# A change to a kernel

A Trainium2 kernel in raw Bass. Each change is traced through the code before it is run; then its result is given, and at the end why.

## The inputs

The reference program's inputs, by name, type and shape:

~~~text
x: float32 [4, 512, 512]
ctx_2048: float32 [4, 512, 512]
mask_BxS2_bk0: bool [4, 512]
L0_attn_in_proj_w: float32 [2320, 512]
L0_attn_out_proj_w: float32 [512, 1024]
L0_attn_D: float32 [16]
L0_attn_dt_bias: float32 [16]
L0_attn_A_log: float32 [16]
L0_attn_bnorm_w: float32 [128]
L0_attn_cnorm_w: float32 [128]
L0_attn_ln_w: float32 [512]
L0_attn_ln_b: float32 [512]
L0_ffn_W_r: float32 [512, 1]
L0_ffn_b_r: float32 [1]
L0_ffn_W1: float32 [512, 2048]
L0_ffn_b1: float32 [2048]
L0_ffn_W2: float32 [2048, 512]
L0_ffn_b2: float32 [512]
L0_ffn_position_ids: int32 [4, 1024]
L0_ffn_cache_position: int32 [1024]
L1_attn_weight_qkv: float32 [768, 512]
L1_attn_weight_proj: float32 [512, 512]
L1_ffn_w1: float32 [1408, 512]
L1_ffn_w2: float32 [512, 1408]
L1_ffn_w3: float32 [1408, 512]
~~~

## The kernel

This version passes the check below. Parts that the changes do not touch are left out, as marked.

~~~python
from contextlib import ExitStack
import numpy as np
import concourse.bass as bass
from concourse import mybir
F32 = mybir.dt.float32
F32R = mybir.dt.float32r
BF16 = mybir.dt.bfloat16
F8 = mybir.dt.float8e4
U32 = mybir.dt.uint32
U8 = mybir.dt.uint8
ALU = mybir.AluOpType
ACT = mybir.ActivationFunctionType
AX = mybir.AxisListType
SIZE = {F32: 4, F32R: 4, BF16: 2, U8: 1, F8: 1}
P = 128
BATCH, SEQ, D = 4, 512, 512
NT = BATCH * SEQ // P
TPB = SEQ // P
KD = D // P
EPS = 1e-5
DI, DS, NH, HD = 1024, 128, 16, 64
DPROJ = 2 * DI + 2 * DS + NH
HG = 4
NG = NH // HG
# ... lines 25 to 28 left out
AH, AKV, AHD = 16, 4, 32
# ... lines 30 to 36 left out
ABS, QUARTERS = 8, 4
MAGIC = 1.5 * 2.0 ** 23
FP8_MAX = 448.0
HANDED_ON = {"squared": ("bc_squared", NT), "d_mean": ("bc_turned", NT), "e_mean": ("bcT_ready", NT),
             "f_mean": ("pair_done", NT), "e_centred": ("cb_ready", NT), "e_back": ("xs_ready", 2 * NT), "f_centred": ("sums_done", NT),
# ... lines 42 to 48 stand in the diff
    def __init__(self, engine, sig):
        self.engine, self.sig, self.seen = engine, sig, {}
    def wait_ge(self, name, count):
        if self.seen.get(name, 0) < count:
            self.engine.wait_ge(self.sig(name), count + HANDED_ON.get(name, (name, 0))[1])
            self.seen[name] = count
# ... lines 55 to 60 left out
class Banks:
    def __init__(self, banks, held):
        self.banks, self.held, self.now = banks, held, 0.0
        self.free = dict.fromkeys(range(len(banks)), 0.0)
        self.of, self.let_go = {}, {}
    def claim(self, w, key, name, count):
        at = min(self.free, key=self.free.get)
        if at in self.let_go:
            w.wait_ge(*self.let_go[at])
        self.let_go[at] = (name, count)
        self.of[key] = self.banks[at]
        long, after = self.held[key[0]]
        self.now += long
        self.free[at] = self.now + after
        return self.banks[at]
    def use(self, some):
        self.free = dict.fromkeys(some, self.now)
class Region:
    def __init__(self, nc, start, end):
        self.nc, self.at, self.end = nc, start, end
    def room(self, shape, dt):
        size = SIZE[dt]
        for extent in shape[1:]:
            size *= extent
        return -(-size // 32) * 32
    def one(self, name, shape, dt=F32):
        at, self.at = self.at, self.at + self.room(shape, dt)
        assert self.at <= self.end, (name, self.at, self.end)
        return self.nc.alloc_sbuf_tensor_at(name, list(shape), dt, offset=at)
    def ring(self, name, count, shape, dt=F32):
        return [self.one(f"{name}_{n}", shape, dt) for n in range(count)]
def decoder_kernel(nc, x_in, ctx_in, ctxT_in, mask_in, win_in, wout_in, d_in, dtb_in, alog_in, bw_in, cw_in,
                   lnw_in, lnb_in, wr_in, br_in, w1_in, b1_in, w2_in, b2_in, wqkv_in, wproj_in,
                   f1_in, f2_in, f3_in, out):
    with ExitStack() as top:
        signals = {}
        def sig(name):
            name = HANDED_ON.get(name, (name, 0))[0]
            if name not in signals:
                signals[name] = top.enter_context(nc.semaphore(name))
# ... lines 101 to 107 stand in the diff
            "e": (3.5, 2), "g": (0.8, 2), "h": (0.8, 3), "down": (2.4, 2)})
# ... lines 109 to 115 stand in the diff
        win_hi, win_lo = (ph.one(n, [P, KD, DPROJ], F32R) for n in ("win_hi", "win_lo"))
        win_end = ph.at
        wout_hi, wout_lo = (ph.one(n, [P, DI // P, D], F32R) for n in ("wout_hi", "wout_lo"))
# ... lines 119 to 140 stand in the diff
        y = ph.ring("y", 2, [P, DI])
        land_at.append(ph.at)
        yT_hi, yT_lo = ph.one("yT_hi", [P, DI], F32R), ph.one("yT_lo", [P, DI], F32R)
        off = ph.one("off", [P, 512])
        state = ph.one("state", [P, DI])
        land = [Region(nc, at, top_end).one(f"land_{n}", [P, KD * 512]) for n, at in enumerate(land_at)]
# ... lines 147 to 152 left out
        rounds = [lands[:n].count(lands[n]) for n in range(NP)]
# ... lines 154 to 159 stand in the diff
            return ap[:, a:b].unsqueeze(2).broadcast_to([P, b - a, HD])
# ... lines 161 to 169 left out
        route = rt.ring("route", BATCH, [P, 8, TPB])
# ... lines 171 to 184 left out
        fs, abs_sum = rt.one("fs", [P, 12]), rt.one("abs_sum", [P, 8])
# ... lines 186 to 190 left out
        ph = Region(nc, rt.at, qtmp_start)
# ... lines 192 to 195 left out
        before = ph.one("before", [P, P])
# ... lines 197 to 208 left out
        ph = Region(nc, rt.at, qtmp_start)
# ... lines 210 to 234 left out
        def spread(name, number, shape, dt=F32, parts=work):
            made = []
            for k in range(number):
                part = next(p for p in parts if p.end - p.at >= Region.room(p, shape, dt) or p is parts[-1])
# ... lines 239 to 248 left out
        at = spread("at", 1, [P, 3, BATCH * AH])[0]
# ... lines 250 to 274 left out
        PRODS, PVS, ADDS = [0], [0], [0]
# ... lines 276 to 291 left out
        def tensor_program(e):
            w = Waits(e, sig)
            def product(bank, pairs, start=True, stop=True):
                for n, (a, b) in enumerate(pairs):
                    made = e.matmul(bank, a, b, start=start and n == 0, stop=stop and n == len(pairs) - 1)
                return made
            def thrice(a_hi, a_lo, b_hi, b_lo):
                return [(a_hi, b_hi), (a_hi, b_lo), (a_lo, b_hi)]
            def turn(bank, src, n, idn):
                for k in range(n):
                    made = e.transpose(bank[:, k * P:(k + 1) * P], src[:, k * P:(k + 1) * P], idn[:])
                return made
            def turn_un(i):
# ... lines 305 to 307 left out
                turn(bank, un, KD, ident).then_inc(sig("u_turned"), 1)
            def project(i, n):
# ... lines 310 to 312 left out
                bank = banks.claim(w, (("proj0", "proj_x", "proj_x", "proj_z", "proj_z")[n], i, n), *let_go)
# ... lines 314 to 316 left out
                product(bank[:, 0:b - a], [pair for k in range(KD) for pair in thrice(
                    hi[:, k, :], lo[:, k, :], win_hi[:, k, a:b], win_lo[:, k, a:b])]).then_inc(sig("projected"), 1)
# ... lines 319 to 333 stand in the diff
                e.matmul(bank[:, 0:P], cb[:], cT[:], start=True, stop=True).then_inc(sig("pair_done"), 1)
# ... lines 335 to 348 stand in the diff
                oi, _ = order_of(m)
                bank = banks.claim(w, ("off", m, n), "off_scaled", 2 * oi + n + 1)
                w.wait_ge("bcT_ready", m + 1)
                w.wait_ge("state_ready", 2 * oi + 2)
                e.matmul(bank[:], cT[:], state[:, n * 512:(n + 1) * 512], start=True, stop=True).then_inc(
                    sig("off_done"), 1)
            def y_product(m, n):
                bank = banks.claim(w, ("y", m, n), "y_added", 2 * m + n + 1)
                w.wait_ge("xs_ready", 2 * m + 2)
                for j in range(NH // 2):
                    h = n * NH // 2 + j
                    w.wait_ge("w_ready", NG * m + h // HG + 1)
                    made = e.matmul(bank[:, j * HD:(j + 1) * HD], wgt[h // HG][:, h % HG, :],
                                    xs[m % 2][:, h * HD:(h + 1) * HD], start=True, stop=True)
                made.then_inc(sig("y_done"), 1)
            def state_product(m):
                if m % TPB == TPB - 1:
                    return
                _, si = order_of(m)
# ... lines 368 to 374 stand in the diff
                w.wait_ge("y_gated", 2 * k + n + 1)
                turn(bank, y[k % 2][:, n * 512:(n + 1) * 512], 4, ident).then_inc(sig("y_turned"), 1)
            def mix_out(k):
                bank = banks.claim(w, ("out", k), "x_mixed", k + 1)
# ... lines 379 to 386 left out
            project(0, 2)
# ... lines 388 to 393 stand in the diff
                if new:
                    project(i, 0)
                if mix:
                    turn_bc(m)
                    sums(m)
# ... lines 399 to 415 left out
                if mix:
                    y_product(m, 0)
                if new:
                    project(i, 3)
# ... lines 420 to 425 stand in the diff
                    y_product(m, 1)
                if old:
                    mix_out(k)
                if mix:
                    state_product(m)
            def turn_u(i):
                bank = banks.claim(w, ("u", i), "uT_hi", NT + i + 1)
                w.wait_ge("u_ready", NT + i + 1)
                turn(bank, b_u[i % 2], KD, ident).then_inc(sig("u_turned"), 1)
# ... lines 435 to 469 left out
            def spread_weights(n):
# ... lines 471 to 474 left out
                w.wait_ge("weighed", b + 1)
# ... lines 476 to 479 left out
            def positions(n):
# ... lines 481 to 483 left out
                bank = banks.claim(w, ("pos", b), "route_step", 7 * b + 6)
# ... lines 485 to 491 stand in the diff
                if c < TPB - 1:
                    return
                bank = banks.claim(w, ("rows", b), "gathered_lo", b + 1)
                w.wait_ge("picked", b + 1)
# ... lines 496 to 529 left out
            def ffn_up(f):
# ... lines 531 to 538 left out
                product(bank[:], pairs).then_inc(sig("up_done"), 1)
            def ffn_down(f):
                w.wait_ge("hT_lo", f + 1)
                w.wait_ge("half_lo_1", f + 1)
                for b in range(BATCH):
                    slots = slice(b * SLOTS, (b + 1) * SLOTS)
                    made = product(accs[b][:], thrice(hT_hi[f % 2][:, slots], hT_lo[f % 2][:, slots],
                                                      half_hi[1][f % 2][:], half_lo[1][f % 2][:]),
                                   start=f == 0, stop=f == KF - 1)
                made.then_inc(sig("down_done"), 1)
# ... lines 549 to 555 stand in the diff
                    ternary_total((0, 6, 13).index(f))
# ... lines 557 to 642 left out
        def vector_program(e):
            w, own = Waits(e, sig), Steps()
            def a_stats(g):
                b, first, end = groups[g]
# ... lines 647 to 672 left out
            def low_uT(i):
                w.wait_ge("uT_hi", i + 1)
                e.tensor_tensor(a_uT_lo[i % 2][:].rearrange("p k n -> p (k n)"), un[:],
                                a_uT_hi[i % 2][:].bitcast(F32).rearrange("p k n -> p (k n)"),
                                ALU.subtract).then_inc(sig("uT_lo"), 1)
            def low_piece(n):
                w.wait_ge("win_hi", n + 1)
                hi, lo, _, _ = todo[n]
                e.tensor_tensor(lo, piece_view(n), hi.bitcast(F32), ALU.subtract).then_inc(sig("win_lo"), 1)
            def dt_raw(i):
                bank = banks.of["proj0", i, 0]
# ... lines 684 to 701 stand in the diff
                bank = banks.of["bcT", m]
                w.wait_ge("bc_turned", m + 1)
# ... lines 704 to 707 left out
                e.tensor_copy(cb[:], bank[:, 0:P])
# ... lines 709 to 735 stand in the diff
                oi, _ = order_of(m)
                half = NH // 2
# ... lines 738 to 741 left out
                e.tensor_tensor(by_head(off[:]), by_head(banks.of["off", m, n][:]),
                                heads(ex[m % 2][:, 0, :], n * half, (n + 1) * half), ALU.mult).then_inc(
                    sig("off_scaled"), 1)
            def gate_y(m, n):
# ... lines 746 to 751 left out
                part = y[m % 2][:, cols]
# ... lines 753 to 755 left out
                e.tensor_tensor(part, part, zs[m % 2][:, cols], ALU.mult).then_inc(sig("y_gated"), 1)
            def gate_z(i, n):
                part = zs[i % 2][:, n * 512:(n + 1) * 512]
# ... lines 759 to 770 left out
            def add_state(m):
# ... lines 772 to 775 left out
                for n in range(2):
                    bank, part = banks.of["state", m, n], state[:, n * 512:(n + 1) * 512]
# ... lines 778 to 808 left out
# ... lines 809 to 821 stand in the diff
                if i + 1 < NT:
                    normal(i + 1)
                if mix:
                    turned_bc(m)
                if new:
                    dt_raw(i)
# ... lines 828 to 840 stand in the diff
                    low_yT(k, 0)
                if mix:
# ... lines 843 to 845 left out
                if mix:
                    weigh_pair(m, 2)
                    gate_y(m, 0)
                if new:
# ... lines 850 to 855 stand in the diff
                    gate_z(i, 1)
                if i == 1:
# ... lines 858 to 868 stand in the diff
                    add_mixed(k)
                if mix:
# ... lines 871 to 925 left out
                e.tensor_scalar(wc, wc, br[:], None, ALU.add).then_inc(sig("weighed"), 1)
# ... lines 927 to 972 left out
                e.tensor_tensor(gathered_lo[:, :, slots], banks.of["rows", b][:].rearrange("p (k s) -> p k s", k=KD),
                                gathered_hi[:, :, slots].bitcast(F32), ALU.subtract).then_inc(sig("gathered_lo"), 1)
# ... lines 975 to 1001 left out
                e.tensor_scalar(inv, inv, FP8_MAX, None, ALU.mult).then_inc(sig("scale_step"), 1)
            def memory_magic(b, n):
                part = wq[:, b].rearrange("p k n -> p (k n)")[:, n * 2 * SEQ:(n + 1) * 2 * SEQ]
# ... lines 1005 to 1288 left out
        def scalar_program(e):
            w = Waits(e, sig)
            def high_piece(n):
                w.wait_ge(f"land_{lands[n]}", 16 * (rounds[n] + 1))
                e.activation(todo[n][0], piece_view(n), ACT.Copy).then_inc(sig("win_hi"), 1)
            def scale_x(i):
# ... lines 1295 to 1297 left out
                e.activation(x[i][:], x[i][:], ACT.Identity, bias=a_rs[b % 2][:, 4, c:c + 1],
                             scale=a_rs[b % 2][:, 3, c:c + 1]).then_inc(sig("x_scaled"), 1)
            def high_uT(i):
# ... lines 1301 to 1303 left out
                e.activation(a_uT_hi[i % 2][:].rearrange("p k n -> p (k n)"), un[:], ACT.Copy).then_inc(sig("uT_hi"), 1)
# ... lines 1305 to 1321 stand in the diff
                w.wait_ge("dt_log", 3 * i + 2)
                e.activation(lg, lg, ACT.Ln, bias=1.0).then_inc(sig("dt_log"), 1)
            def keep_xs(i, n):
# ... lines 1325 to 1329 left out
                e.activation(xs[i % 2][:, n * 512:(n + 1) * 512], banks.of["proj_x", i, 1 + n][:], ACT.Copy).then_inc(
                    sig("xs_ready"), 1)
            def tanh_z(i, n):
                w.wait_ge("projected", 5 * i + 4 + n)
                if i >= 2:
                    w.wait_ge("y_gated", 2 * (i - 2) + 2)
                e.activation(zs[i % 2][:, n * 512:(n + 1) * 512], banks.of["proj_z", i, 3 + n][:], ACT.Tanh,
                             scale=0.5).then_inc(sig("z_tanh"), 1)
            def exp_sums(m):
                w.wait_ge("sums_done", m + 1)
                if m >= 2:
                    w.wait_ge("state_decayed", decay_count(m - 2))
                    w.wait_ge("off_scaled", 2 * off_count(m - 2))
# ... lines 1343 to 1348 stand in the diff
                    w.wait_ge("y_done", 2 * (m - 1) + q // 2 + 1)
                else:
                    w.wait_ge("win_lo", 5)
                w.wait_ge("decay_summed", G + 1)
                e.activation(wgt[q][:].rearrange("p a b -> p (a b)"), banks.of["decay", G][:], ACT.Exp).then_inc(
                    sig("decay_exp"), 1)
            def high_yT(k, n):
                w.wait_ge("y_turned", 2 * k + n + 1)
# ... lines 1357 to 1369 left out
            e.activation(nega[:], nega[:], ACT.Exp).then_inc(sig("nega_exp"), 1)
# ... lines 1371 to 1375 left out
            scale_x(0)
# ... lines 1377 to 1382 stand in the diff
                if mix:
# ... lines 1384 to 1404 left out
                if mix:
                    exp_decay(m, 2)
                if new:
# ... lines 1408 to 1416 stand in the diff
                if i >= 2:
                    w.wait_ge(f"{name}_rstd", 3 * (i - 2) + 1)
                w.wait_ge("squared", squared[0])
                e.activation(b_squares[:], x[i][:], ACT.Square, bias=mv[:, 1:2], accum_out=mv[:, 2:3]).then_inc(
# ... lines 1421 to 1434 left out
            def normal_v(i):
# ... lines 1436 to 1439 left out
                e.activation(u3[b % 2][:, c, :], x[i][:], ACT.Identity, bias=route[b][:, 0, c:c + 1],
                             scale=route[b][:, 1, c:c + 1]).then_inc(sig("v_ready"), 1)
# ... lines 1442 to 1537 left out
            def keep_x(i):
                b, c = divmod(i, TPB)
                w.wait_ge("kept_ready", 4 * b + 4)
                e.activation(x[i][:], x[i][:], ACT.Identity, bias=route[b][:, 0, c:c + 1],
                             scale=route[b][:, 1, c:c + 1]).then_inc(sig("x_kept"), 1)
# ... lines 1543 to 1584 left out
            def silu(n, p):
# ... lines 1586 to 1591 left out
                e.activation(f_h[n % 2][:, a:b], banks.of["g", n, p][:, 0:b - a], ACT.Silu,
                             scale=fm[n % 12][:, 4:5]).then_inc(sig("g_ready"), 1)
# ... lines 1594 to 1683 left out
        def gpsimd_program(e):
            w = Waits(e, sig)
            def diagonal(ap, start, op, pattern, slope, fill, name, n):
                e.memset(ap, start).then_inc(sig(name), 1)
                w.wait_ge(name, n + 1)
                e.affine_select(out=ap, in_=ap, compare_op=op, fill=fill, base=0, pattern=[[pattern, P]],
                                channel_multiplier=slope).then_inc(sig(name), 1)
            def stats(g):
                b, first, end = groups[g]
                r1, r2, rr, gain, shift, tmp = (a_rs[b % 2][:, n, first:end] for n in range(6))
                mean, var = a_mv[b % 2][:, first:end, 0], a_mv[b % 2][:, first:end, 1]
                half, n = mhalf[:, 0:end - first], 10 * g
# ... lines 1696 to 1709 left out
                e.tensor_tensor(r2, r2, half, ALU.pow).then_inc(sig("stat_step"), 1)
                w.wait_ge("stat_step", n + 6)
                e.tensor_tensor(rr, r1, r2, ALU.mult).then_inc(sig("stat_step"), 1)
                e.tensor_scalar(gain, r1, 1.0, 1.0, ALU.add, ALU.mult).then_inc(sig("stat_step"), 1)
# ... lines 1714 to 1716 left out
            def root_bc(i):
                s = sq[i % 2]
                w.wait_ge("bc_squared", i + 1)
                e.tensor_scalar(s[:, 0:2], s[:, 0:2], 1.0 / DS, EPS, ALU.mult, ALU.add).then_inc(sig("bc_rms"), 1)
# ... lines 1721 to 1753 stand in the diff
                    w.wait_ge("y_turned", 2 * (m - 2) + 2)
                else:
                    w.wait_ge("win_lo", 6)
                e.tensor_tensor(by_head(y[m % 2][:]), by_head(xs[m % 2][:]), heads(dvec, 0, NH), ALU.mult).then_inc(
                    sig("y_skip"), 1)
            def add_off(m, n):
# ... lines 1760 to 1765 left out
                e.tensor_tensor(y[m % 2][:, cols], y[m % 2][:, cols], off[:], ALU.add).then_inc(sig("y_off"), 1)
            def weigh_xs(m):
# ... lines 1768 to 1772 left out
                e.tensor_tensor(by_head(xs[m % 2][:]), by_head(xs[m % 2][:]), heads(ex[m % 2][:, 1, :], 0, NH),
                                ALU.mult).then_inc(sig("xs_weighted"), 1)
            diagonal(ident[:], 0.0, ALU.not_equal, -1, 1, 1.0, "consts", 0)
            e.memset(ones[:], 1.0).then_inc(sig("consts"), 1)
# ... lines 1777 to 1797 stand in the diff
                if i + 2 < NT and (i + 2) % TPB == 0:
                    stats((i + 2) // TPB + 1)
                if mix:
                    add_off(m, 0)
# ... lines 1802 to 1810 stand in the diff
                    w.wait_ge(f"{name}_rstd", 3 * i - 3)
                e.tensor_scalar(mv[:, 1:2], total, -1.0, 1.0 / D, ALU.mult, ALU.mult).then_inc(sig(f"{name}_mean"), 1)
            def row_deviation(i, name, mv, scale, shift, read):
# ... lines 1814 to 1816 left out
                e.tensor_scalar(scale, mv[:, 2:3], 1.0 / D, EPS, ALU.mult, ALU.add).then_inc(sig(f"{name}_rstd"), 1)
                w.wait_ge(f"{name}_rstd", 3 * i + 1)
                e.tensor_tensor(scale, scale, mhalf[:, 0:1], ALU.pow).then_inc(sig(f"{name}_rstd"), 1)
                w.wait_ge(f"{name}_rstd", 3 * i + 2)
                e.tensor_scalar(shift, mv[:, 1:2], scale, 1.0, ALU.mult, ALU.mult).then_inc(sig(f"{name}_rstd"), 1)
# ... lines 1822 to 1831 left out
            def keep_factors(n):
# ... lines 1833 to 1835 left out
                shift, scale, sel, acc = (route[b][:, k, :] for k in (0, 1, 4, 5))
# ... lines 1837 to 1854 left out
            def by_block(b, n, scale):
                part = wq[:, b].rearrange("p k n -> p (k n)")[:, n * 2 * SEQ:(n + 1) * 2 * SEQ]
                return part.rearrange("p (g n) -> p g n", n=P), bscale[:, b, scale, n * 2 * KD:(n + 1) * 2 * KD] \
                    .unsqueeze(2).broadcast_to([P, 2 * KD, P])
            def scale_up(b, n):
                view, scale = by_block(b, n, 2)
                w.wait_ge("scale_step", 3 * b + 3)
                w.wait_ge("scored", TPB * b + TPB)
                e.tensor_tensor(view, view, scale, ALU.mult).then_inc(sig("q_step"), 1)
# ... lines 1864 to 1867 left out
                e.tensor_tensor(half_memory(b, n), half_memory(b, n), qtmp[:], ALU.add).then_inc(sig("q_step"), 1)
# ... lines 1869 to 1872 left out
            def scale_down(b, n):
                view, scale = by_block(b, n, 3)
                w.wait_ge("q_step", 4 * (2 * b + n) + 3)
                e.tensor_tensor(view, view, scale, ALU.mult).then_inc(sig("q_step"), 1)
# ... lines 1877 to 1933 left out
            def attend_part(n, t):
                if t > n % BATCH:
                    return
                turn = PVS[n] + t - 1
# ... lines 1938 to 2173 left out
~~~

## The check

Each version is built for the chip and then run in the instruction-level simulator with its race detector on. The run must end, and the outputs must be finite and agree with the reference within bounds. A version can fail by a data race, a semaphore race, a deadlock, NaN or inf, wrong values, a read of memory that it has not written, or a refusal by the build. The simulator fills memory that was never written with NaN and refuses most reads of bytes that still belong to an earlier tile. The race detector takes semaphore waits and drains, with what follows from them, as order. Queue order serves between TensorE's matmuls and transposes, except in the row-tile case below; on another engine it does not order a compute instruction's write after an earlier compute instruction's read, whatever the distance. It also counts as data races, when nothing orders them, two engines on one PSUM bank and 32-partition quadrant, reads included; two matmuls from different row tiles of one tiling mode into one bank and quadrant; and two Pool instructions in which different Q7 cores both read or both write the same 16 partitions, the cores being counted from each operand's start partition. A wait on an engine's compute instruction covers its earlier compute instructions. Most reads of SBUF or PSUM bytes last written under another tensor's name are refused, padding included.

## Change 1, to the kernel above

~~~diff
--- before.py
+++ after.py
@@ -42,7 +42,9 @@
              "f_scale": ("ex_ready", NT), "f_rounded": ("y_skip", NT), "h_scale": ("x_scaled", NT),
              "oT_lo": ("z_ready", 2 * NT), "wproj_hi": ("yT_hi", 2 * NT), "wproj_lo": ("yT_lo", 2 * NT),
              "h_rounded": ("out_done", NT), "h_gain": ("bc_scaled", NT), "v_ready": ("y_done", 2 * NT),
-             "q_step": ("y_gated", 2 * NT), "u_mean": ("y_turned", 2 * NT), "v_mean": ("y_added", 2 * NT)}
+             "q_step": ("y_gated", 2 * NT), "u_mean": ("y_turned", 2 * NT), "v_mean": ("y_added", 2 * NT),
+             "tops_made": ("z_tanh", 2 * NT), "limits_made": ("dt_log", 3 * NT), "limits_turned": ("bc_rms", 2 * NT),
+             "scale_step": ("cum_done", NT), "weighed": ("cum_hi", NT), "picked": ("cum_lo", NT)}
 def behind(n, lags):
     return [n - lag if 0 <= n - lag < NT else None for lag in range(lags)]
 class Waits:
@@ -101,7 +103,7 @@
             return signals[name]
         banks = Banks([top.enter_context(nc.psum_tensor(f"bank{i}", [P, 512], F32)) for i in range(8)], {
             "un": (0.5, 4.5), "proj0": (1.5, 7), "proj_x": (2.8, 2), "proj_z": (2.8, 3), "bcT": (0.3, 2.5),
-            "sums": (0.6, 2), "pair": (0.3, 2), "decay": (0.6, 2.5), "off": (0.9, 3), "y": (1.8, 3), "state": (0.9, 3),
+            "sums": (0.6, 2), "cum": (0.2, 2), "pair": (0.3, 2), "decay": (0.6, 2.5), "off": (0.9, 3), "y": (1.8, 3), "state": (0.9, 3),
             "yT": (0.5, 7.5), "out": (5.5, 2), "u": (0.5, 2.5), "scores": (3.5, 3), "p": (0.5, 2), "read": (3.5, 3),
             "row": (0.6, 2), "pos": (0.5, 2), "rows": (5, 3), "place": (0.5, 2), "acc": (0, 0), "up": (2.8, 2),
             "scatter": (0.9, 2), "du": (0.5, 3), "qkv": (2.1, 2), "o": (0.5, 2), "attended": (3.5, 2), "eu": (0.5, 2), "limits": (0.3, 12), "total": (0.3, 5),
@@ -109,7 +111,7 @@
         top_end = nc.sbuf_usable_end // 32 * 32
         fixed = Region(nc, -(-nc.sbuf_base // 32) * 32, top_end)
         x = fixed.ring("x", NT, [P, D])
-        ident, ones = fixed.one("ident", [P, P]), fixed.one("ones", [P, P])
+        ident, ones = fixed.one("ident", [P, P]), fixed.one("ones", [P, 1])
         mhalf = fixed.one("mhalf", [P, 8])
         b_sum = fixed.one("b_sum", [P, NT])
         ph = Region(nc, fixed.at, top_end)
@@ -119,22 +121,25 @@
         lnw, lnb = ph.one("lnw", [P, KD]), ph.one("lnb", [P, KD])
         bw, cw, bcw = (ph.one(n, [P, 1]) for n in ("bw", "cw", "bcw"))
         dvec, dtb, nega = (ph.one(n, [P, NH]) for n in ("dvec", "dtb", "nega"))
+        upto_start = ph.at
         upto, beyond = ph.one("upto", [P, P]), ph.one("beyond", [P, P])
-        beyond_r = ph.one("beyond_r", [P, P], F32R)
+        upto_r = Region(nc, upto_start, ph.at).one("upto_r", [P, P], F32R)
+        eye_h, band, signs = ph.one("eye_h", [P, NH // 2]), ph.one("band", [P, 2 * DS // NH]), ph.one("signs", [P, 2])
         a_st = ph.one("a_st", [P, TPB, 6])
         a_mv = ph.ring("a_mv", 2, [P, TPB, 2])
         a_rs = ph.ring("a_rs", 2, [P, 6, TPB])
         un = ph.one("un", [P, D])
         a_uT_hi, a_uT_lo = (ph.ring(n, 2, [P, KD, P], F32R) for n in ("a_uT_hi", "a_uT_lo"))
-        bc = ph.ring("bc", 2, [P, 2 * DS])
+        bs, cs = ph.ring("bs", 2, [P, DS]), ph.one("cs", [P, DS])
         sq = ph.ring("sq", 2, [P, 4])
-        dt = ph.ring("dt", 2, [P, 4, NH])
-        dth = ph.ring("dth", 2, [P, NH], F32R)
+        dt = ph.ring("dt", 2, [P, 3, NH])
+        cum = ph.one("cum", [P, P], F32R)
+        cum_s = ph.ring("cum_s", 2, [P, P], F32R)
         cb, cT = ph.one("cb", [P, P]), ph.one("cT", [P, P])
         xs, zs = ph.ring("xs", 2, [P, DI]), ph.ring("zs", 2, [P, DI])
         ex = ph.ring("ex", 2, [P, 3, NH])
         land_at = [ph.at]
-        da_hi, da_lo = (ph.ring(n, 4, [P, HG // 2, P], F32R) for n in ("da_hi", "da_lo"))
+        cum_h = ph.ring("cum_h", NG, [P, HG, P], F32R)
         land_at.append(ph.at)
         wgt = ph.ring("wgt", NG, [P, HG, P])
         land_at.append(ph.at)
@@ -154,6 +159,13 @@
         groups = [(0, 0, 1), (0, 1, TPB)] + [(b, 0, TPB) for b in range(1, BATCH)]
         def group_of(i):
             return min(i, 1) if i < TPB else i // TPB + 1
+        far_rows, head_rows = (slice(P // 2, P // 2 + 3), slice(0, 3)), (slice(0, P // 2), slice(P // 2, P))
+        def decay_rows(q):
+            return slice(0, P if q // 2 else P // 2 + 3)
+        def by_half(ap):
+            return ap.rearrange("p (g v k s h) -> p s g v k h", g=2, v=2, k=2, s=2)
+        def bc_half(i, n):
+            return cs if n else bs[i % 2]
         def piece_view(n):
             return land[lands[n]][:, 0:KD * todo[n][3]].rearrange("p (k n) -> p k n", k=KD)
         def heads(ap, a, b):
@@ -319,15 +331,24 @@
             def turn_bc(m):
                 bank = banks.claim(w, ("bcT", m), "bcT_ready", m + 1)
                 w.wait_ge("bc_scaled", m + 1)
-                turn(bank, bc[m % 2], 2, ident).then_inc(sig("bc_turned"), 1)
+                for n in range(2):
+                    made = e.transpose(bank[:, n * P:(n + 1) * P], bc_half(m, n)[:], ident[:])
+                made.then_inc(sig("bc_turned"), 1)
             def sums(m):
                 bank = banks.claim(w, ("sums", m), "ex_ready", m + 1)
                 w.wait_ge("consts", 8)
-                w.wait_ge("dt_step", 6 * m + 6)
-                da = dt[m % 2][:, 2, :]
-                e.matmul(bank[:, 0:NH], upto[:], da, start=True, stop=True)
-                e.matmul(bank[:, NH:2 * NH], beyond[:], da, start=True, stop=True)
-                e.matmul(bank[:, 2 * NH:3 * NH], ones[:], da, start=True, stop=True).then_inc(sig("sums_done"), 1)
+                w.wait_ge("mixer_consts", 1)
+                w.wait_ge("dt_step", 7 * m + 4)
+                logs = dt[m % 2][:, 2, :]
+                e.matmul(bank[:, 0:NH], upto_r[:].bitcast(F32), logs, start=True, stop=True)
+                e.matmul(bank[:, NH:2 * NH], beyond[:], logs, start=True, stop=True)
+                e.matmul(bank[:, 2 * NH:3 * NH], ones[:].broadcast_to([P, P]), logs, start=True, stop=True).then_inc(
+                    sig("sums_done"), 1)
+            def running(i):
+                bank = banks.claim(w, ("cum", i), "cum_lo", i + 1)
+                w.wait_ge("mixer_consts", 1)
+                w.wait_ge("dt_step", 7 * i + 7)
+                e.matmul(bank[:, 0:P], cum[:], upto_r[:], start=True, stop=True).then_inc(sig("cum_done"), 1)
             def pair(m):
                 bank = banks.claim(w, ("pair", m), "cb_ready", m + 1)
                 w.wait_ge("bcT_ready", m + 1)
@@ -335,14 +356,12 @@
             def decay(m, q):
                 G = NG * m + q
                 bank = banks.claim(w, ("decay", G), "decay_exp", G + 1)
-                w.wait_ge("mixer_consts", 1)
-                w.wait_ge("da_hi", G + 1)
-                w.wait_ge("da_lo", G + 1)
-                for k in range(2):
-                    n = (2 * G + k) % 4
-                    made = product(bank[:, k * 2 * P:(k + 1) * 2 * P],
-                                   [(beyond_r[:], half[n][:].rearrange("p a b -> p (a b)")) for half in (da_hi, da_lo)])
-                made.then_inc(sig("decay_summed"), 1)
+                w.wait_ge("far_rows", 17)
+                w.wait_ge("cum_shaped", 2 * m + 2)
+                w.wait_ge("cum_spread", G + 1)
+                rows = decay_rows(q)
+                e.matmul(bank[:], cum_s[q // 2][rows, :], cum_h[q][rows].rearrange("p a b -> p (a b)"), start=True,
+                         stop=True).then_inc(sig("decay_summed"), 1)
             def off_product(m, n):
                 if m % TPB == 0:
                     return
@@ -368,7 +387,7 @@
                 for n in range(2):
                     bank = banks.claim(w, ("state", m, n), "state_ready", 2 * si + n + 1)
                     w.wait_ge("xs_weighted", si + 1)
-                    e.matmul(bank[:], bc[m % 2][:, 0:DS], xs[m % 2][:, n * 512:(n + 1) * 512],
+                    e.matmul(bank[:], bs[m % 2][:], xs[m % 2][:, n * 512:(n + 1) * 512],
                              start=True, stop=True).then_inc(sig("state_done"), 1)
             def turn_y(k, n):
                 bank = banks.claim(w, ("yT", k, n), "yT_lo", 2 * k + n + 1)
@@ -388,6 +407,7 @@
             project(0, 3)
             turn_un(1)
             project(0, 4)
+            running(0)
             for i in range(1, NT + 2):
                 m, k = i - 1, i - 2
                 new, mix, old = i < NT, m < NT, 0 <= k
@@ -420,6 +440,7 @@
                 if mix:
                     decay(m, 3)
                 if new:
+                    running(i)
                     project(i, 4)
                 if mix:
                     off_product(m, 1)
@@ -485,7 +506,7 @@
                 w.wait_ge("consts", 10)
                 w.wait_ge("route_step", 7 * b + 5)
                 e.matmul(bank[:, 0:TPB], before[:], route[b][:, 4, :], start=True, stop=False)
-                e.matmul(bank[:, 0:TPB], ones[:], route[b][:, 5, :], start=False, stop=True).then_inc(
+                e.matmul(bank[:, 0:TPB], ones[:].broadcast_to([P, P]), route[b][:, 5, :], start=False, stop=True).then_inc(
                     sig("route_turn"), 1)
             def gather(n):
                 b, c = divmod(n, TPB)
@@ -549,7 +570,7 @@
             def ternary_total(n):
                 bank = banks.claim(w, ("total", n), "total_kept", n + 1)
                 w.wait_ge("abs_summed", ABS * (n + 1))
-                e.matmul(bank[:, 0:ABS], ones[:], abs_sum[:], start=True, stop=True).then_inc(sig("totalled"), 1)
+                e.matmul(bank[:, 0:ABS], ones[:].broadcast_to([P, P]), abs_sum[:], start=True, stop=True).then_inc(sig("totalled"), 1)
             ffn_up(0)
             for f in range(KF):
                 if f in (0, 6, 13):
@@ -684,18 +705,14 @@
                 w.wait_ge("small_loaded", 80)
                 w.wait_ge("bc_squared", i + 1)
                 if i:
-                    w.wait_ge("dt_step", 6 * i)
-                if i >= 2:
-                    w.wait_ge("sums_done", i - 1)
-                    w.wait_ge("da_hi", NG * (i - 1))
-                    w.wait_ge("da_lo", NG * (i - 1))
+                    w.wait_ge("dt_step", 7 * i)
                 e.tensor_tensor(dt[i % 2][:, 0, :], bank[:, 2 * DS:2 * DS + NH], dtb[:], ALU.add).then_inc(
                     sig("dt_step"), 1)
             def scale_bc(i):
                 bank = banks.of["proj0", i, 0]
                 w.wait_ge("bc_rms", 2 * i + 2)
                 for n in range(2):
-                    made = e.tensor_scalar(bc[i % 2][:, n * DS:(n + 1) * DS], bank[:, n * DS:(n + 1) * DS],
+                    made = e.tensor_scalar(bc_half(i, n)[:], bank[:, n * DS:(n + 1) * DS],
                                            sq[i % 2][:, 2 + n:3 + n], None, ALU.mult)
                 made.then_inc(sig("bc_scaled"), 1)
             def turned_bc(m):
@@ -709,27 +726,31 @@
                 w.wait_ge("mixer_consts", 2)
                 e.tensor_scalar(cT[:], bank[:, P:2 * P], bcw[:], None, ALU.mult).then_inc(sig("bcT_ready"), 1)
             def mask_pair(m):
-                w.wait_ge("consts", 6)
+                w.wait_ge("mixer_consts", 1)
                 w.wait_ge("pair_done", m + 1)
-                e.tensor_tensor(cb[:], banks.of["pair", m][:, 0:P], upto[:], ALU.mult).then_inc(sig("cb_ready"), 1)
-            def spread_hi(m, q):
-                G = NG * m + q
-                w.wait_ge("dt_step", 6 * m + 6)
-                if G >= 2:
-                    w.wait_ge("decay_summed", G - 1)
-                for k in range(2):
-                    h = q * HG + k * HG // 2
-                    made = e.tensor_tensor(
-                        da_hi[(2 * G + k) % 4][:], upto[:].unsqueeze(1).broadcast_to([P, HG // 2, P]),
-                        dth[m % 2][:, h:h + HG // 2].bitcast(F32).unsqueeze(2).broadcast_to([P, HG // 2, P]),
-                        ALU.mult)
-                made.then_inc(sig("da_hi"), 1)
+                e.tensor_tensor(cb[:], banks.of["pair", m][:, 0:P], upto_r[:].bitcast(F32), ALU.mult).then_inc(sig("cb_ready"), 1)
+            def low_cum(i):
+                w.wait_ge("cum_hi", i + 1)
+                for first in (P // 4, 3 * P // 4):
+                    rows = slice(first, first + P // 4)
+                    made = e.tensor_tensor(cum[rows, :], banks.of["cum", i][rows, 0:P], cum[rows, :].bitcast(F32),
+                                           ALU.subtract)
+                made.then_inc(sig("cum_lo"), 1)
+            def spread_cum(i, q):
+                rows, first = head_rows[q // 2], q % 2 * HG
+                w.wait_ge("cum_shaped", 2 * i + 2)
+                if i:
+                    w.wait_ge("decay_summed", NG * (i - 1) + q + 1)
+                e.tensor_tensor(cum_h[q][rows], cum[rows, :].bitcast(F32).unsqueeze(1).broadcast_to([P // 2, HG, P]),
+                                eye_h[rows, first:first + HG].unsqueeze(2).broadcast_to([P // 2, HG, P]),
+                                ALU.mult).then_inc(sig("cum_spread"), 1)
             def weigh_pair(m, q):
                 G = NG * m + q
                 w.wait_ge("decay_exp", G + 1)
                 w.wait_ge("cb_ready", m + 1)
-                e.tensor_tensor(wgt[q][:], wgt[q][:], cb[:].unsqueeze(1).broadcast_to([P, HG, P]),
-                                ALU.mult).then_inc(sig("w_ready"), 1)
+                e.scalar_tensor_tensor(out=wgt[q][:], in0=wgt[q][:], scalar=1.0,
+                                       in1=cb[:].unsqueeze(1).broadcast_to([P, HG, P]), op0=ALU.min,
+                                       op1=ALU.mult).then_inc(sig("w_ready"), 1)
             def scale_off(m, n):
                 if m % TPB == 0:
                     return
@@ -809,13 +830,20 @@
             low_piece(4)
             low_uT(1)
             w.wait_ge("consts", 8)
-            e.tensor_copy(beyond_r[:], beyond[:]).then_inc(sig("mixer_consts"), 1)
+            e.tensor_copy(upto_r[:], upto[:]).then_inc(sig("mixer_consts"), 1)
             w.wait_ge("small_loaded", 80)
             e.tensor_tensor(bcw[:], bw[:], cw[:], ALU.mult).then_inc(sig("mixer_consts"), 1)
+            e.tensor_reduce(eye_h[:], ident[:].rearrange("p (b h) -> p h b", h=NH // 2), AX.X, ALU.add)
+            e.tensor_reduce(band[:], ident[:].rearrange("p (b h) -> p b h", h=NH // 2), AX.X, ALU.add).then_inc(
+                sig("mixer_consts"), 1)
+            w.wait_ge("mixer_consts", 3)
+            e.tensor_reduce(signs[:], band[:].rearrange("p (b s) -> p s b", s=2), AX.X, ALU.add).then_inc(
+                sig("mixer_consts"), 1)
             gate_z(0, 0)
-            spread_hi(0, 0)
-            spread_hi(0, 1)
             gate_z(0, 1)
+            low_cum(0)
+            for q in range(NG):
+                spread_cum(0, q)
             for i in range(1, NT + 2):
                 m, k = i - 1, i - 2
                 new, mix, old = i < NT, m < NT, 0 <= k
@@ -828,13 +856,11 @@
                     scale_bc(i)
                 if mix:
                     mask_pair(m)
-                    spread_hi(m, 2)
                 if i + 1 < NT:
                     scale_un(i + 1)
                 if mix:
                     weigh_pair(m, 0)
                     weigh_pair(m, 1)
-                    spread_hi(m, 3)
                 if i == 1:
                     low_piece(5)
                 if old:
@@ -850,6 +876,8 @@
                     gate_z(i, 0)
                 if mix:
                     weigh_pair(m, 3)
+                if new:
+                    low_cum(i)
                 if old:
                     low_yT(k, 1)
                 if new:
@@ -858,11 +886,15 @@
                     low_piece(6)
                 if mix:
                     scale_off(m, 1)
+                if new:
+                    spread_cum(i, 0)
+                    spread_cum(i, 1)
+                if mix:
                     gate_y(m, 1)
                     decay_state(m)
                 if new:
-                    spread_hi(i, 0)
-                    spread_hi(i, 1)
+                    spread_cum(i, 2)
+                    spread_cum(i, 3)
                 if i + 3 < NT and (i + 3) % TPB == 0:
                     a_stats((i + 3) // TPB + 1)
                 if old:
@@ -1305,17 +1337,17 @@
             def square_bc(i):
                 bank = banks.of["proj0", i, 0]
                 w.wait_ge("projected", 5 * i + 1)
+                if i:
+                    w.wait_ge("bc_turned", i)
                 if i >= 2:
-                    w.wait_ge("bc_scaled", i - 1)
-                    w.wait_ge("bc_turned", i - 1)
                     w.wait_ge("state_done", 2 * state_count(i - 2))
                 for n in range(2):
-                    made = e.activation(bc[i % 2][:, n * DS:(n + 1) * DS], bank[:, n * DS:(n + 1) * DS], ACT.Square,
+                    made = e.activation(bc_half(i, n)[:], bank[:, n * DS:(n + 1) * DS], ACT.Square,
                                         accum_out=sq[i % 2][:, n:n + 1])
                 made.then_inc(sig("bc_squared"), 1)
             def log_dt(i):
                 raw, lg = dt[i % 2][:, 0, :], dt[i % 2][:, 1, :]
-                w.wait_ge("dt_step", 6 * i + 1)
+                w.wait_ge("dt_step", 7 * i + 1)
                 e.activation(lg, raw, ACT.Abs).then_inc(sig("dt_log"), 1)
                 w.wait_ge("dt_log", 3 * i + 1)
                 e.activation(lg, lg, ACT.Exp, scale=-1.0).then_inc(sig("dt_log"), 1)
@@ -1343,6 +1375,22 @@
                     w.wait_ge("xs_weighted", state_count(m - 2))
                 e.activation(ex[m % 2][:].rearrange("p a h -> p (a h)"), banks.of["sums", m][:, 0:3 * NH],
                              ACT.Exp).then_inc(sig("ex_ready"), 1)
+            def high_cum(i):
+                w.wait_ge("cum_done", i + 1)
+                e.activation(cum[:], banks.of["cum", i][:, 0:P], ACT.Copy).then_inc(sig("cum_hi"), 1)
+            def shape_cum(i):
+                w.wait_ge("mixer_consts", 4)
+                w.wait_ge("far_rows", 17)
+                w.wait_ge("cum_lo", i + 1)
+                if i:
+                    w.wait_ge("decay_summed", NG * i)
+                for g, rows in enumerate(head_rows):
+                    made = e.activation(cum_s[g][rows, :], cum[rows, :].bitcast(F32), ACT.Identity,
+                                        bias=signs[rows, 0:1], scale=signs[rows, 1:2])
+                made.then_inc(sig("cum_shaped"), 1)
+                w.wait_ge("cum_shaped", 2 * i + 1)
+                e.activation(cum[:], cum[:].bitcast(F32), ACT.Identity, bias=signs[:, 1:2],
+                             scale=signs[:, 0:1]).then_inc(sig("cum_shaped"), 1)
             def exp_decay(m, q):
                 G = NG * m + q
                 if m:
@@ -1377,6 +1425,8 @@
             tanh_z(0, 0)
             tanh_z(0, 1)
             scale_x(1)
+            high_cum(0)
+            shape_cum(0)
             for i in range(1, NT + 2):
                 m, k = i - 1, i - 2
                 new, mix, old = i < NT, m < NT, 0 <= k
@@ -1408,9 +1458,12 @@
                     tanh_z(i, 0)
                 if mix:
                     exp_decay(m, 3)
+                if new:
+                    high_cum(i)
                 if old:
                     high_yT(k, 1)
                 if new:
+                    shape_cum(i)
                     tanh_z(i, 1)
             def square_rows(i, name, mv):
                 w.wait_ge(f"{name}_mean", i + 1)
@@ -1721,33 +1774,56 @@
                 w.wait_ge("bc_rms", 2 * i + 1)
                 e.tensor_tensor(s[:, 2:4], s[:, 0:2], mhalf[:, 0:2], ALU.pow).then_inc(sig("bc_rms"), 1)
             def decay_logs(i):
-                raw, lg, da, low = (dt[i % 2][:, n, :] for n in range(4))
+                raw, lg, logs = (dt[i % 2][:, n, :] for n in range(3))
+                plus, minus = (by_half(cum[:])[:, n] for n in range(2))
+                twice = logs.rearrange("p (g h) -> p g h", g=2).unsqueeze(2).broadcast_to([P, 2, 2, NH // 2])
                 w.wait_ge("dt_log", 3 * i + 3)
+                if i:
+                    w.wait_ge("cum_spread", NG * i)
                 if i >= 2:
                     w.wait_ge("sums_done", i - 1)
-                    w.wait_ge("da_hi", NG * (i - 1))
-                e.tensor_scalar(da, raw, 0.0, -1.0, ALU.max, ALU.mult).then_inc(sig("dt_step"), 1)
-                w.wait_ge("dt_step", 6 * i + 2)
-                e.tensor_tensor(da, da, lg, ALU.subtract).then_inc(sig("dt_step"), 1)
+                e.tensor_scalar(logs, raw, 0.0, -1.0, ALU.max, ALU.mult).then_inc(sig("dt_step"), 1)
+                w.wait_ge("dt_step", 7 * i + 2)
+                e.tensor_tensor(logs, logs, lg, ALU.subtract).then_inc(sig("dt_step"), 1)
                 w.wait_ge("nega_exp", 1)
-                w.wait_ge("dt_step", 6 * i + 3)
-                e.tensor_tensor(da, da, nega[:], ALU.mult).then_inc(sig("dt_step"), 1)
-                w.wait_ge("dt_step", 6 * i + 4)
-                e.tensor_copy(dth[i % 2][:], da).then_inc(sig("dt_step"), 1)
-                w.wait_ge("dt_step", 6 * i + 5)
-                e.tensor_tensor(low, da, dth[i % 2][:].bitcast(F32), ALU.subtract).then_inc(sig("dt_step"), 1)
-            def spread_lo(m, q):
-                G = NG * m + q
+                w.wait_ge("dt_step", 7 * i + 3)
+                e.tensor_tensor(logs, logs, nega[:], ALU.mult).then_inc(sig("dt_step"), 1)
+                w.wait_ge("dt_step", 7 * i + 4)
+                e.tensor_copy(plus[:, :, :, 0, :], twice).then_inc(sig("dt_step"), 1)
+                w.wait_ge("dt_step", 7 * i + 5)
+                e.tensor_tensor(plus[:, :, :, 1, :], twice, plus[:, :, :, 0, :].bitcast(F32), ALU.subtract).then_inc(
+                    sig("dt_step"), 1)
+                w.wait_ge("dt_step", 7 * i + 6)
+                both = cum[:].rearrange("p (a s h) -> p s a h", s=2, h=NH // 2)
+                e.tensor_scalar(both[:, 1], both[:, 0].bitcast(F32), -1.0, 1.0, ALU.mult, ALU.mult).then_inc(
+                    sig("dt_step"), 1)
+            def hide_before():
+                n = 0
+                w.wait_ge("consts", 8)
+                for g, rows in enumerate(far_rows):
+                    for part, start, fill in ((off[rows, 0:P], 1.0, 0.0), (off[rows, P:2 * P], 0.0, -2.0 ** 100)):
+                        e.memset(part, start).then_inc(sig("far_rows"), 1)
+                        w.wait_ge("far_rows", n + 1)
+                        e.affine_select(out=part, in_=part, compare_op=ALU.is_ge, fill=fill, base=-(P // 4),
+                                        pattern=[[1, P]], channel_multiplier=-(P // 4)).then_inc(sig("far_rows"), 1)
+                        w.wait_ge("far_rows", n + 2)
+                        n += 2
+                e.memset(cum_s[1][0:P // 2].bitcast(F32), 0.0).then_inc(sig("far_rows"), 1)
+                w.wait_ge("far_rows", 9)
+                for g, rows in enumerate(far_rows):
+                    e.tensor_copy(cum_s[g][rows, :], off[rows, 0:P]).then_inc(sig("far_rows"), 1)
+                    w.wait_ge("far_rows", 10 + g)
+            def hide_columns():
                 w.wait_ge("win_lo", 1)
-                w.wait_ge("dt_step", 6 * m + 6)
-                if G >= 2:
-                    w.wait_ge("decay_summed", G - 1)
-                for k in range(2):
-                    h = q * HG + k * HG // 2
-                    made = e.tensor_tensor(
-                        da_lo[(2 * G + k) % 4][:], upto[:].unsqueeze(1).broadcast_to([P, HG // 2, P]),
-                        dt[m % 2][:, 3, h:h + HG // 2].unsqueeze(2).broadcast_to([P, HG // 2, P]), ALU.mult)
-                made.then_inc(sig("da_lo"), 1)
+                w.wait_ge("dt_step", 7)
+                for n, q in enumerate((2, 3)):
+                    e.memset(cum_h[q][0:P // 2].bitcast(F32), 0.0).then_inc(sig("far_rows"), 1)
+                    w.wait_ge("far_rows", 12 + n)
+                for q in range(NG):
+                    rows = far_rows[q // 2]
+                    e.tensor_copy(cum_h[q][rows], off[rows, P:2 * P].unsqueeze(1).broadcast_to([3, HG, P])).then_inc(
+                        sig("far_rows"), 1)
+                    w.wait_ge("far_rows", 14 + q)
             def skip_y(m):
                 w.wait_ge("xs_ready", 2 * m + 2)
                 if m >= 2:
@@ -1777,21 +1853,18 @@
             e.memset(mhalf[:], -0.5).then_inc(sig("consts"), 1)
             diagonal(upto[:], 1.0, ALU.is_ge, 1, -1, 0.0, "consts", 4)
             diagonal(beyond[:], 1.0, ALU.is_gt, -1, 1, 0.0, "consts", 6)
-            w.wait_ge("consts", 8)
+            hide_before()
             stats(0)
             stats(1)
             root_bc(0)
             decay_logs(0)
-            spread_lo(0, 0)
-            spread_lo(0, 1)
+            hide_columns()
             for i in range(1, NT + 2):
                 m = i - 1
                 new, mix = i < NT, m < NT
                 if new:
                     root_bc(i)
                 if mix:
-                    spread_lo(m, 2)
-                    spread_lo(m, 3)
                     skip_y(m)
                 if new:
                     decay_logs(i)
@@ -1802,9 +1875,6 @@
                     add_off(m, 1)
                 if mix:
                     weigh_xs(m)
-                if new:
-                    spread_lo(i, 0)
-                    spread_lo(i, 1)
             def row_mean(i, name, summed, total, mv):
                 w.wait_ge(summed, i + 1)
                 if i >= 2:
~~~

### Trace

1. Hunks in order.
   - `HANDED_ON`: six later semaphores move onto `z_tanh`, `dt_log`, `bc_rms`, `cum_done`, `cum_hi`, `cum_lo`.
   - `Banks`: gains a `"cum"` hold time.
   - Buffers: `ones` becomes [P,1]. `upto_r` overlays `upto`. `eye_h`, `band`, `signs`, `cum`, `cum_s`, `cum_h`, `bs`, `cs` replace `beyond_r`, `bc`, `dth`, `da_hi`, `da_lo`; `dt` loses a row.
   - TensorE: `turn_bc`, `sums`, new `running`, `decay` as one matmul, `state_product`, three broadcast `ones` operands.
   - VectorE: `dt_raw`, `scale_bc`, `mask_pair`, `low_cum`, `spread_cum`, `weigh_pair`, and constants under `mixer_consts`.
   - ScalarE: `square_bc`, `log_dt`, `high_cum`, `shape_cum`.
   - GpSimd: `decay_logs`, `hide_before`, `hide_columns`; `spread_lo` goes.

2. Space, in bytes per partition. `ones` 512→32 is -480; `beyond_r` -512; `eye_h`+`band`+`signs` = 32+64+32 = +128; `bc` 2048→1536 is -512; `dt` 512→384 is -128; `dth` -128; `cum`+`cum_s` +1536; `da_*` 8·1024 against `cum_h` 4·2048 is 0. The net is -96, so nothing grows.

3. Does the algebra give the decay? `cum` columns are (g v k s h): s=1 negates s=0, and k splits the logs into rounded and rest. `running` multiplies by `upto_r`, giving rows of cumulative sums. `high_cum` rounds them; `low_cum` replaces rows 32–63 and 96–127 (v=1) by the remainder. `signs[:,0]` is 1 where p//8 is even. Hence `cum_s` holds 1 on plus rows and -cum on minus rows, and `cum` becomes cum on plus rows and 1 on minus rows. `eye_h[p,h]` is 1 when p%8==h. The product is cum[t]-cum[s] for each head, with heads 0–7 in rows 0–63 and 8–15 in rows 64–127. Values agree.

4. The far rows: `affine_select` keeps j ≥ 32(p+1), p=0..2. One part is 1 for late s, the other -2^100 for early t, so s in a later 32-block than t gets a huge negative exponent. Inside one block with s>t the exponent may be positive; `op0=ALU.min` with 1.0 precedes the multiply by a masked zero, so a finite value above 1 would become 1·0. Whether an infinity arises depends on input ranges in unprinted lines; at most 31 steps enter the exponent.

5. Are any rows of the decay operands unwritten? For q=0,1, `decay_rows` is 0:67: rows 0–63 come from `spread_cum` and `shape_cum`, 64–66 from the two hide functions. For q=2,3 all 128 are read: 64–127 from the spread and shape, 0–63 from a memset, then 0–2 overwritten. Every row read has a writer under the same name. Rows 67–127 of `cum_h[0]` keep landing bytes but are never read.

6. `far_rows` count: four memset/select pairs give 8, the `cum_s[1]` memset 9, two copies 11, two `cum_h` memsets 13, four copies 17. Waits are n+1, n+2, 9, 10+g, 12+n, 14+q, ending at 17. Each Pool step that starts at partition 64, where core numbering shifts, is followed by its own wait, which the Trainium skill's GPSIMD page demands between different cores. `hide_columns` also begins behind `dt_step` 7, covering earlier Pool work.

7. Does `cum_h` collide with `land_0`? Both start at `land_at[0]` and both are 8192 bytes. Pool waits `win_lo` 1, which follows `win_hi` 1. VectorE's spread waits `cum_shaped` 2, behind ScalarE's `far_rows` 17, behind that wait. The old `da_lo` filled the upper half of the same area on the same wait; a later round in `land_0` would have struck it, and the areas under `wgt` and `y` wait for `win_lo` 5 and 6. The list itself is left out, but nothing printed contradicts this.

8. `off` serves as scratch. VectorE first writes it in `scale_off(1,0)`, after `off_done`, issued by TensorE after `decay(0,*)` waited `far_rows` 17. Pool's reads are ordered before it.

9. `upto_r` over `upto`: the copy waits `consts` 8, reads `upto` as `upto`, and writes the same addresses as `upto_r`. `sums`, `running` and `mask_pair` then read `upto_r` after `mixer_consts` 1. `beyond` is a separate 512 bytes. No stale name is read.

10. `cum` lifetime for i=1. Pool waits `cum_spread` 4 before writing, and VectorE's four spreads of i=0 give 4. `running(1)` waits `dt_step` 14: one increment from `dt_raw` and six from Pool per tile make 7. ScalarE overwrites after `cum_done` 2; VectorE's low pass waits `cum_hi` 2; `shape_cum` waits `cum_lo` 2 and `decay_summed` 4, and its in-place pass waits `cum_shaped` 3; spreads wait `cum_shaped` 4. At i=15 the numbers are 60, 112, 16, 16, 16, 60, 31 and 32. Every read-to-write turn has a wait.

11. `dt` rows: column 2 waits `sums_done` i-1 on Pool, its writer. Column 0 waits `dt_step` 7i, behind all earlier readers. The `da_*` waits in `dt_raw` went with `dth` and row 3.

12. Single `cs`: `square_bc(i)` waits `bc_turned` i, so tile i-1 has been transposed; that also implies `bc_scaled` i, replacing the removed wait and protecting `sq`. `bs` still waits `state_done` for i-2.

13. Is there a cycle in iteration i? TensorE issues `decay(m,3)`, `running(i)`, `project(i,4)`. ScalarE runs `exp_decay(m,3)`, `high_cum(i)`, `high_yT(k,1)`, `shape_cum(i)`, `tanh_z(i,1)`. VectorE runs `weigh_pair(m,3)`, `low_cum(i)`, `low_yT(k,1)`, `gate_z(i,1)`, then spreads. Pool issues `decay_logs(i)` before both `add_off` calls. Each wait points to something earlier. Of the releases examined, the `yT` bank of (k,1) is freed after `low_cum(i)`; its hold of 7.5 makes it an unlikely choice for `cum`. Part of the TensorE order is left out, so bank choice cannot be fully replayed.

14. `cum` bank: ScalarE reads it, then VectorE after `cum_hi`, and the bank is freed on `cum_lo`; no two engines overlap on it.

15. Handed-on totals: `z_tanh` 32, `dt_log` 48, `bc_rms` 32, and `cum_done`, `cum_hi`, `cum_lo` 16 each from `running(0)` plus fifteen trips. They match the offsets, and none of these targets appears twice in the printed table. Six new names less two removed and six shared is a fall of two semaphores.

16. Operand legality. `low_cum` has one PSUM input, starting at partitions 32 and 96 with 32 rows. `spread_cum` inputs share a start quadrant. `ones[:].broadcast_to([P, P])` is a zero-step stationary operand; the Trainium skill gives a column step range including 0 for fast weight load, not a ban. The `.bitcast(F32)` memsets feed F32R tensors with zeros; the Trainium skill does not say whether a builder check objects. `eye_h` is covered by the wait for `mixer_consts` 3, and `signs` by 4.

17. Forecast: no printed line gives a fault. The riskiest access is `cum_h` over `land_0`, closed by `w.wait_ge("win_lo", 1)` with `far_rows` 17. What remains is the unseen bank order, the input range, and next-phase overlays on slightly shifted buffers. A pass is the likelier result.

Verdict before the run: it passes the check (chance of passing: 66 in 100).

### Result

The version passed the check.

## Why change 1 passed

A near version failed with a data race:

~~~text
RaceCondition: Single-core race (core 0)
WRITE(cum_104) without proper synchronization with prior op READ(cum_104) which is Activation instruction #21, but this WRITE is only synchronized with Activation instructions through #20.
Prior Instruction I-8883 : ACT Activation wait:S[cum_lo]>=1 out=[dt.float32r@cum_s_0_105_set:[[128, 64], [1, 128]]] in=[dt.float32@cum_104_set:[[128, 64], [1, 128]], dt.float32@signs_86_set:[[2, 64], [1, 1]], dt.float32@signs_86_set+1:[[2, 64], [1, 1]], 0] func=ActivationFunctionType.Identity 
[cut]
~~~

From that version to this one:

~~~diff
--- before.py
+++ after.py
@@ -358,5 +358,5 @@
                 bank = banks.claim(w, ("decay", G), "decay_exp", G + 1)
                 w.wait_ge("far_rows", 17)
-                w.wait_ge("cum_shaped", m + 1)
+                w.wait_ge("cum_shaped", 2 * m + 2)
                 w.wait_ge("cum_spread", G + 1)
                 rows = decay_rows(q)
@@ -739,5 +739,5 @@
             def spread_cum(i, q):
                 rows, first = head_rows[q // 2], q % 2 * HG
-                w.wait_ge("cum_shaped", i + 1)
+                w.wait_ge("cum_shaped", 2 * i + 2)
                 if i:
                     w.wait_ge("decay_summed", NG * (i - 1) + q + 1)
@@ -1386,6 +1386,8 @@
                     w.wait_ge("decay_summed", NG * i)
                 for g, rows in enumerate(head_rows):
-                    e.activation(cum_s[g][rows, :], cum[rows, :].bitcast(F32), ACT.Identity, bias=signs[rows, 0:1],
-                                 scale=signs[rows, 1:2])
+                    made = e.activation(cum_s[g][rows, :], cum[rows, :].bitcast(F32), ACT.Identity,
+                                        bias=signs[rows, 0:1], scale=signs[rows, 1:2])
+                made.then_inc(sig("cum_shaped"), 1)
+                w.wait_ge("cum_shaped", 2 * i + 1)
                 e.activation(cum[:], cum[:].bitcast(F32), ACT.Identity, bias=signs[:, 1:2],
                              scale=signs[:, 0:1]).then_inc(sig("cum_shaped"), 1)
~~~

The place most likely to break is `shape_cum`. Two activations read `cum` to fill `cum_s[0]` and `cum_s[1]`. A third on the same engine then overwrites `cum[:]`. The deciding rule is the check's: outside TensorE, queue order does not order a compute instruction's write after an earlier compute instruction's read.

In the near version only the third activation incremented, and nothing waited between. Its message names the prior read, I-8883, the activation that fills `cum_s_0` from `cum_104` behind `cum_lo`>=1. The writer is cut off, but the lines that differ add only a wait between these reads and the in-place pass, with the recounts it needs, and the version with them passes; so the writer is the in-place pass.

Here `made.then_inc(sig("cum_shaped"), 1)` sits on the second read, and a wait on it covers the first. `w.wait_ge("cum_shaped", 2 * i + 1)` then holds the overwrite. A tile now adds two, so `decay` and `spread_cum` must wait for `2 * m + 2` and `2 * i + 2`: 2 for tile 0, 32 for tile 15. The later readers thus still wait for the overwrite rather than for the half-way count.

The Trainium skill calls ScalarE strict FIFO and says back-to-back ACTIVATEs overlap by about 93 ns. It does not settle this write after a read, and the near version on a chip is not run.

The trace in hindsight. The forecast was right. Step 10 decided it: "its in-place pass waits `cum_shaped` 3" is the wait the near version lacked, and its counts for tiles 1 and 15 recount correctly.



Step 16's fast-weight-load range does not bear on `ones`, an F32 operand, since the skill limits that mode to non-FP32. The pass shows that the build and simulator accept the broadcast operand and the bitcast memsets.

Step 7 rested on the left-out landing list, step 4 on unseen input ranges, and step 13 guessed at bank choice ("an unlikely choice"). The pass settles these for the simulator and the test's inputs. It also shows no fault from the shifted next-phase buffers named in the last step.

To carry over. When a ScalarE sequence reads a buffer and then overwrites it in place, check for an increment on the last read and a wait before the write; then recount every other wait on that semaphore for the added increment.
